# Moving the layer-norm centring and the second split residual from VectorE to GpSimd

A Trainium2 kernel in raw Bass, reviewed for correctness before it was run.

## The reference

~~~python
import numpy as np
import jax
import jax.numpy as jnp
def _softmax(x, axis=-1):
    return jax.nn.softmax(x, axis=axis)
def _gelu(x):
    return jax.nn.gelu(x, approximate=True)
def _silu(x):
    return jax.nn.silu(x)
def _sigmoid(x):
    return jax.nn.sigmoid(x)
def _layernorm(x, axis=-1, eps=1e-05):
    m = jnp.mean(x, axis=axis, keepdims=True)
    v = jnp.var(x, axis=axis, keepdims=True)
    return (x - m) / jnp.sqrt(v + eps)
def _scatter_add(tgt, idx, src, axis=0):
    return tgt.at[idx].add(src)
def _segment_sum(src, seg, n):
    return jax.ops.segment_sum(src, seg, n)
kernel_name = 'mk_gnn_preln_d2_gnn_r8_7b52c6'
def setup_inputs(seed: int=0):
    np.random.seed(seed)
    _w = jnp.asarray
    def _rec_inputs():
        import jax
        import jax.numpy as jnp
        _gk = jax.random.key(seed)
        x = -0.000202 + 1 * jax.random.normal(jax.random.fold_in(_gk, 1), (6250, 128), jnp.float32)
        src = jax.random.randint(jax.random.fold_in(_gk, 2), (100000,), 0, 6250, jnp.int32)
        dst = jnp.minimum((6250 * jax.random.uniform(jax.random.fold_in(_gk, 3), (100000,)) ** 2.0).astype(jnp.int32), 49999)
        _o = jnp.argsort(dst, stable=True)
        src = src[_o]
        dst = dst[_o]
        edge_attr_128 = -4.21973e-05 + 0.999841 * jax.random.normal(jax.random.fold_in(_gk, 11), (100000, 128), jnp.float32)
        return (x, src, dst, edge_attr_128)
    x, src, dst, edge_attr_128 = _rec_inputs()
    def _L0_gnn_setup():
        import jax, jax.numpy as jnp
        import numpy as np
        N = 6250
        E = 100000
        F_IN = 128
        H = 128
        def _sage_conv(x, src, dst, W_nbr, W_root, b):
            msgs = x[src]
            summed = jax.ops.segment_sum(msgs, dst, num_segments=N)
            deg = jax.ops.segment_sum(jnp.ones((src.shape[0], 1), x.dtype), dst, num_segments=N)
            agg = summed / jnp.maximum(deg, 1.0)
            return agg @ W_nbr + x @ W_root + b
        key = jax.random.key(seed)
        ks = jax.random.split(key, 8)
        s = 1.0 / np.sqrt(F_IN)
        sh = 1.0 / np.sqrt(H)
        return {'x': jax.random.normal(ks[0], (N, F_IN), dtype=jnp.float32), 'edge_index': jax.random.randint(ks[1], (2, E), 0, N, dtype=jnp.int64), 'W1_nbr': jax.random.normal(ks[2], (F_IN, H), dtype=jnp.float32) * s, 'W1_root': jax.random.normal(ks[3], (F_IN, H), dtype=jnp.float32) * s, 'b1': jnp.zeros((H,), dtype=jnp.float32), 'W2_nbr': jax.random.normal(ks[4], (H, H), dtype=jnp.float32) * sh, 'W2_root': jax.random.normal(ks[5], (H, H), dtype=jnp.float32) * sh, 'b2': jnp.zeros((H,), dtype=jnp.float32)}
    _L0_gnn_all = _L0_gnn_setup()
    _L0_gnn_in = {k: v for k, v in _L0_gnn_all.items() if k in ('W1_nbr', 'W1_root', 'b1', 'W2_nbr', 'W2_root', 'b2')}
    del _L0_gnn_all
    def _L1_gnn_setup():
        import jax, jax.numpy as jnp
        import numpy as np
        BN_EPS = 1e-05
        key = jax.random.key(seed)
        k1, k2, k3, k4 = jax.random.split(key, 4)
        N, E, H, ED = (12500, 75000, 128, 128)
        node_feats = jax.random.normal(k1, (N, H), dtype=jnp.float32)
        edge_feats = jax.random.normal(k2, (E, ED), dtype=jnp.float32)
        W = jax.random.normal(k3, (2 * H, 2 * H + ED), dtype=jnp.float32) * 0.05
        b = jnp.zeros((2 * H,), dtype=jnp.float32)
        gamma = jnp.ones((2 * H,), dtype=jnp.float32)
        beta = jnp.zeros((2 * H,), dtype=jnp.float32)
        edge_index = jax.random.randint(k4, (2, E), 0, N, dtype=jnp.int64)
        return {'node_feats': node_feats, 'edge_feats': edge_feats, 'W': W, 'b': b, 'gamma': gamma, 'beta': beta, 'edge_index': edge_index}
    _L1_gnn_all = _L1_gnn_setup()
    _L1_gnn_in = {k: v for k, v in _L1_gnn_all.items() if k in ('W', 'b', 'gamma', 'beta')}
    del _L1_gnn_all
    return {'x': x, 'src': src, 'dst': dst, 'edge_attr_128': edge_attr_128, 'L0_gnn_W1_nbr': _L0_gnn_in['W1_nbr'], 'L0_gnn_W1_root': _L0_gnn_in['W1_root'], 'L0_gnn_b1': _L0_gnn_in['b1'], 'L0_gnn_W2_nbr': _L0_gnn_in['W2_nbr'], 'L0_gnn_W2_root': _L0_gnn_in['W2_root'], 'L0_gnn_b2': _L0_gnn_in['b2'], 'L1_gnn_W': _L1_gnn_in['W'], 'L1_gnn_b': _L1_gnn_in['b'], 'L1_gnn_gamma': _L1_gnn_in['gamma'], 'L1_gnn_beta': _L1_gnn_in['beta']}
def reference(x, src, dst, edge_attr_128, L0_gnn_W1_nbr, L0_gnn_W1_root, L0_gnn_b1, L0_gnn_W2_nbr, L0_gnn_W2_root, L0_gnn_b2, L1_gnn_W, L1_gnn_b, L1_gnn_gamma, L1_gnn_beta):
    import jax
    import jax.numpy as jnp
    def _L0_gnn_ref(x, edge_index, W1_nbr, W1_root, b1, W2_nbr, W2_root, b2):
        import jax, jax.numpy as jnp
        import numpy as np
        N = 6250
        E = 100000
        F_IN = 128
        H = 128
        def _sage_conv(x, src, dst, W_nbr, W_root, b):
            msgs = x[src]
            summed = jax.ops.segment_sum(msgs, dst, num_segments=N)
            deg = jax.ops.segment_sum(jnp.ones((src.shape[0], 1), x.dtype), dst, num_segments=N)
            agg = summed / jnp.maximum(deg, 1.0)
            return agg @ W_nbr + x @ W_root + b
        src, dst = (edge_index[0], edge_index[1])
        h = jax.nn.relu(_sage_conv(x, src, dst, W1_nbr, W1_root, b1))
        out = _sage_conv(h, src, dst, W2_nbr, W2_root, b2)
        return out
    def _L1_gnn_ref(node_feats, edge_feats, W, b, gamma, beta, edge_index):
        import jax, jax.numpy as jnp
        import numpy as np
        BN_EPS = 1e-05
        H = node_feats.shape[1]
        src = edge_index[0]
        dst = edge_index[1]
        z = jnp.concatenate([node_feats[src], node_feats[dst], edge_feats], axis=1)
        z = z @ W.T + b
        mean = jnp.mean(z, axis=0)
        var = jnp.mean(jnp.square(z - mean), axis=0)
        z = (z - mean) * jax.lax.rsqrt(var + BN_EPS) * gamma + beta
        msg = jax.nn.sigmoid(z[:, :H]) * jax.nn.softplus(z[:, H:])
        agg = jnp.zeros_like(node_feats).at[src].add(msg)
        return node_feats + agg
    edge_index = jnp.stack([src, dst])
    h = jnp.maximum(_layernorm(x, axis=-1), 0.0)
    x = x + _L0_gnn_ref(h, edge_index, L0_gnn_W1_nbr, L0_gnn_W1_root, L0_gnn_b1, L0_gnn_W2_nbr, L0_gnn_W2_root, L0_gnn_b2)
    h = jnp.maximum(_layernorm(x, axis=-1), 0.0)
    x = x + _L1_gnn_ref(h, edge_attr_128, L1_gnn_W, L1_gnn_b, L1_gnn_gamma, L1_gnn_beta, edge_index)
    return x
_drawn_inputs = setup_inputs
def setup_inputs(seed=0):
    import zlib
    import numpy as np
    out = dict(_drawn_inputs(seed))
    spreads = {'L0_gnn_b1': (0.0, 0.316),
     'L0_gnn_b2': (0.0, 0.305),
     'L1_gnn_b': (0.0, 0.8),
     'L1_gnn_gamma': (1.0, 0.2),
     'L1_gnn_beta': (0.0, 0.1)}
    factors = {}
    for name, (base, spread) in spreads.items():
        noise = np.random.default_rng([zlib.crc32(name.encode()), seed]).standard_normal(out[name].shape)
        drawn = base * np.exp(spread * noise) if base else spread * noise
        out[name] = jnp.asarray(drawn.astype(out[name].dtype))
    for name, factor in factors.items():
        out[name] = (out[name] * factor).astype(out[name].dtype)
    return out
~~~

## The kernel before

This version passed the check below.

Parts that the change does not touch are left out, as marked.

~~~python
import concourse.bass as bass
from concourse import mybir
from contextlib import ExitStack
def build_gnn(nc, x, src_cols, dst_cols, src_rows, dst_rows, edge_t, w1n, w1r, w2n, w2r, b1, b2,
              wab, wc, lb, gamma_beta, out, edges):
    F32, BF16, I32, I16 = mybir.dt.float32, mybir.dt.bfloat16, mybir.dt.int32, mybir.dt.int16
    ALU = mybir.AluOpType
    ACT = mybir.ActivationFunctionType
    AX = mybir.AxisListType
    ds = bass.ds
    P = 128
    NP, F = x.shape
    NT = NP // P
    NB = 7
    NI = NT // NB
    GT = 4
    GE = GT * P
    NG = edge_t.shape[0]
    TILES = NG * GT
    E = edges
    SL = 4
    ITER = NG // SL
    ACC_OF = [n % 5 for n in range(SL * GT - 1)] + [5]
    ACCS = max(ACC_OF) + 1
    H2 = 2 * F
    F3 = 3 * F
    EPS = 1e-5
    SUBS = [(0, 3), (3, 5), (5, 7)]
    CH = len(SUBS) * NI
    assert NI * NB == NT and ITER * SL == NG and NG % 4 == 0 and NT == ITER
    HALF = NG // 2
    ctx = ExitStack()
    with ctx:
        def sb(name, shape, dt=F32):
            return ctx.enter_context(nc.sbuf_tensor(name, shape, dt))
        def dram(name, shape, dt=F32):
            return nc.dram_tensor(name, shape, dt).ap()
        def sem(name):
            return ctx.enter_context(nc.semaphore(name))
# ... lines 40 to 46 left out
        X = sb("X", [P, NT, F])
        H = sb("H", [P, NT, F])
        Q = sb("Q", [P, 3, NT, H2], BF16)
# ... lines 50 to 55 left out
        WAB = sb("WAB", [P, 2 * H2])
        WC = sb("WC", [P, H2])
        B1, B2 = sb("B1", [P, F]), sb("B2", [P, F])
        LB = sb("LB", [P, 2])
        GB = sb("GB", [P, 4])
# ... lines 61 to 74 left out
        ARENA = 11776
        arena = sb("arena", [P, ARENA])
        q_space = Q[:].rearrange("p a b c -> p (a b c)").bitcast(F32)
        def carve(space, at, *shape, dt=F32):
            n = 1
            for d in shape:
                n *= d
            w = n if dt in (F32, I32) else n // 2
            assert at + w <= space.shape[1], (at, w)
            v = space[:, at:at + w]
# ... lines 85 to 91 left out
        AGG, _ = carve(arena, 0, NT, F + 1)
# ... lines 93 to 108 left out
        gw_i, a = carve(q_space, a, 2, dt=I32)
        zero, a = carve(q_space, a, F)
        stat, a = carve(q_space, a, 6, NT)
        o_s, a = carve(q_space, a, 2, NB * F)
        rest, a = carve(q_space, a, 3, NB * F)
        parts, _ = carve(q_space, a, 5, NB * F3, dt=BF16)
        a = a + 3 * NB * F3 // 2
        rows, a = carve(q_space, a, SL * GT, F3, dt=BF16)
        onehot, a = carve(q_space, a, 2, GE, dt=BF16)
        s16, a = carve(q_space, a, 2, GE, dt=I16)
        junk, a = carve(q_space, a, 2, P)
        hs, a = carve(q_space, a, F)
        hst, a = carve(q_space, a, F)
        zin, a = carve(q_space, 0, SL, 2 * GE)
        soft, a = carve(q_space, a, SL, 2 * GE)
        s16b, a = carve(q_space, a, SL, GE, dt=I16)
        msg_t, a = carve(q_space, a, 2, GE)
        msg, a = carve(q_space, a, 2, GE)
        same, a = carve(q_space, a, 2, GE)
        drow, a = carve(q_space, a, SL, GE)
        fin, a = carve(q_space, 0, 3, ACCS * NB * F)
        PS = ctx.enter_context(nc.psum_tensor("PS", [P, 8, 512], F32))
        ps_agg = PS[:, 0, 0:F + 1]
        def banks(n):
            return PS[:, n:n + 2, :].rearrange("p a b -> p (a b)")[:, 0:NB * F]
        def bc(ap, n):
            return ap.unsqueeze(2).to_broadcast([ap.shape[0], ap.shape[1], n])
        def rep(ap, n):
            return ap.unsqueeze(1).to_broadcast([ap.shape[0], n, ap.shape[1]])
        class Sems:
            pass
        def ring(name, n):
            return [sem(f"{name}{k}") for k in range(n)]
        def split_sems(k, name):
            k.source = sem(f"{name}_source")
            k.part, k.rest = ring(f"{name}_part", 3), ring(f"{name}_rest", 2)
            k.stored = ring(f"{name}_stored", 5)
        def norm_sems(k, name):
            k.centred, k.squared = sem(f"{name}_centred"), sem(f"{name}_squared")
            k.squares_used = sem(f"{name}_squares_used")
            k.var, k.root = sem(f"{name}_var"), sem(f"{name}_root")
        in_idx, in_x, in_w = sem("in_idx"), ring("in_x", NI), sem("in_w")
        iota_done, consts = sem("iota_done"), sem("consts")
        natural_ready = sem("natural_ready")
        natural_stored, words_in = sem("natural_stored"), sem("words_in")
        zero_ready, acc_zeroed = sem("zero_ready"), sem("acc_zeroed")
        wait_done = sem("wait_done")
        floats_ready = sem("floats_ready")
        chain = sem("dve_chain")
        ln = Sems()
        split_sems(ln, "ln")
        norm_sems(ln, "ln")
        agg_zeroed = sem("agg_zeroed")
        idx_ready, rows_landed = ring("idx_ready", SL), ring("rows_landed", SL)
        conv, node = [], []
        for c in range(2):
            k = Sems()
            k.onehot_ready, k.sum_ready = sem(f"conv{c}_onehot_ready"), sem(f"conv{c}_sum_ready")
            k.sum_added, k.counted = sem(f"conv{c}_sum_added"), sem(f"conv{c}_counted")
            k.s16_landed = ring(f"conv{c}_s16_landed", 2)
            k.group_done, k.finished = sem(f"conv{c}_group_done"), sem(f"conv{c}_finished")
            conv.append(k)
            n = Sems()
            n.product = sem(f"node{c}_product")
            if c == 0:
                split_sems(n, "node0")
            else:
                norm_sems(n, "node1")
                n.x_ready, n.h_ready, n.stored = sem("node1_x_ready"), sem("node1_h_ready"), sem("node1_stored")
            n.root_staged, n.root_turned = sem(f"root{c}_staged"), sem(f"root{c}_turned")
            n.root_lhs, n.root_product, n.root_done = (
                sem(f"root{c}_lhs"), sem(f"root{c}_product"), sem(f"root{c}_done"))
            node.append(n)
        pq = Sems()
        pq.turned, pq.evicted, pq.product = sem("pq_turned"), sem("pq_evicted"), sem("pq_product")
        pq.p_ready, pq.p_stored = sem("pq_p_ready"), ring("pq_p_stored", 2)
        pq.part, pq.rest = ring("pq_part", 3), ring("pq_rest", 2)
        p1 = Sems()
        p1.oht_ready, p1.oht_used, p1.evicted = sem("pass1_oht_ready"), sem("pass1_oht_used"), sem("pass1_evicted")
# ... lines 188 to 231 left out
        def back(i, s, n):
            i, s = (i, s - n) if s >= n else (i - 1, s - n + SL)
            if isinstance(i, int) and not 0 <= i < ITER:
                return None
            return i, s
        def rows_of(tab, i):
# ... lines 238 to 242 left out
        def square(tab, g):
            return tab[ds(g, 1)].rearrange("a p e -> (a p) e")
        def node_tiles(t, i):
            return t[:, i * NB:(i + 1) * NB, :].rearrange("p a b -> p (a b)")
        def as_tiles(ap):
            return ap.rearrange("p (a b) -> p a b", b=F)
        def part(i, j):
            return parts[:, i % 5, :].rearrange("p (a b) -> p a b", b=F3)[:, :, j * F:(j + 1) * F]
        def pq_tiles(c):
# ... lines 252 to 266 left out
        def _(sp):
# ... lines 268 to 286 left out
            def store_parts(k, tab):
                for i in range(NI):
                    sp.wait_ge(k.part[2], i + 1)
                    sp.dma_start(rows_of(tab, i), parts[:, i % 5, :].rearrange("p (j f) -> p j f", f=F3)
                                 ).then_inc(k.stored[i % 5], 16)
            def load_src(c):
                with sp.Fori(0, ITER) as i:
# ... lines 294 to 297 left out
                    if c == 0:
                        zero_rows(i)
            store_parts(ln, h_tab[0])
            sp.wait_ge(zero_ready, 1)
            for k in range(ACCS):
                sp.dma_start(acc_tab[k][NP:NP + P, :], zero).then_inc(acc_zeroed, 16)
            load_src(0)
            store_parts(node[0], h_tab[1])
            load_src(1)
            for i in range(NI):
                sp.wait_ge(node[1].x_ready, i + 1)
                sp.dma_start(rows_of(acc_tab[0], i), X[:, i * NB:(i + 1) * NB, :]).then_inc(node[1].stored, 16)
            for i in range(NI + 1):
                if i < NI:
                    sp.wait_ge(node[1].h_ready, i + 1)
                    sp.dma_start(rows_of(acc_tab[1], i), H[:, i * NB:(i + 1) * NB, :]).then_inc(node[1].stored, 16)
                if i >= 1:
                    sp.wait_ge(pq.p_ready, len(SUBS) * i)
# ... lines 316 to 320 left out
            all_stored(sp, pq.p_stored)
            sp.wait_ge(pq.part[2], CH)
            sp.sem_inc(p1.z_free, 2)
            for s in range(SL):
                load_edges(s, s)
            def edges_in_z_out(i, s):
                g, q, n = i * SL + s, s % 2, i * 2 + s // 2
                if not (isinstance(i, int) and i == ITER - 1):
                    sp.wait_ge(p1.done, g + SL + 1)
                    load_edges(g + SL, s)
# ... lines 331 to 347 left out
                    g = i * SL + s
                    sp.wait_ge(p2.soft_ready, g + 1)
                    sp.wait_ge(p2.same_ready, g + 1)
                    sp.dma_start(zin[:, s, :], square(z_tab, g)).then_inc(p2.z_in[s], 16)
                    sp.dma_start(s16b[:, s, :], row16(src16_tab, g)).then_inc(p2.z_in[s], 16)
            def store_out(i):
                q = i % 3
                sp.wait_ge(fin_step, (ACCS - 1) * (i + 1))
                sp.dma_start(runs_of(out, i), fin[:, q, 0:NB * F]).then_inc(fin_out[q], 16)
            for k in range(ACCS):
                sp.wait_ge(p2.scattered[k], 16 * ITER * ACC_OF.count(k))
            for i in range(NI):
                q = i % 3
                if i >= 3:
                    sp.wait_ge(fin_out[q], 16 * (i // 3))
                for k in range(ACCS):
                    sp.dma_start(fin[:, q, k * NB * F:(k + 1) * NB * F], runs_of(acc_tab[k], i)).then_inc(fin_in[q], 16)
                if i >= 1:
                    store_out(i - 1)
            store_out(NI - 1)
            all_stored(sp, fin_out)
        @block.gpsimd
        def _(pool):
            nc.gpsimd.iota(iota_i[:], pattern=[[1, F]], base=0, channel_multiplier=0).then_inc(iota_done, 1)
            nc.gpsimd.iota(win_i[:, 0, :], pattern=[[-P, NT]], base=0, channel_multiplier=0).then_inc(iota_done, 1)
            nc.gpsimd.iota(win_i[:, 1, :], pattern=[[P, NT]], base=0, channel_multiplier=1).then_inc(iota_done, 1)
            nc.gpsimd.memset(zero, 0.0).then_inc(zero_ready, 1)
            nc.gpsimd.memset(ones[:], 1.0)
            nc.gpsimd.memset(ones_bf[:], 1.0)
            nc.gpsimd.memset(AGG, 0.0).then_inc(agg_zeroed, 1)
            def gather_all(n, table, buf, width):
                with pool.Fori(0, ITER) as i:
                    for s in range(SL):
                        pool.wait_ge(idx_ready[s], i + (n * ITER + 1))
                        pool.sem_inc(wait_done, 1)
                        for t in range(s * GT, s * GT + GT):
                            nc.gpsimd.indirect_dma_start(buf[:, t, 0:width], None, table,
                                                         bass.IndirectOffsetOnAxis(idx_slot[:, t:t + 1], 0)
                                                         ).then_inc(rows_landed[s], 16)
            all_stored(pool, ln.stored)
            gather_all(0, h_tab[0], rows, F3)
            pool.wait_ge(node[0].part[0], NI)
            nc.gpsimd.memset(AGG, 0.0).then_inc(agg_zeroed, 1)
            all_stored(pool, node[0].stored)
            gather_all(1, h_tab[1], rows, F3)
            all_stored(pool, pq.p_stored)
            gather_all(2, p_tab, prow, H2)
            def scatter(i, s):
                g = i * SL + s
                pool.wait_ge(p2.drow_ready, g + 3)
                if s == 1 and not isinstance(i, int):
                    pool.wait_ge(p2.scattered[ACCS - 1], i * 16)
                for k in range(GT):
                    n = s * GT + k
                    acc = ACC_OF[n]
                    before = ACC_OF[:n].count(acc)
                    if not isinstance(i, int) or before:
                        pool.wait_ge(p2.scattered[acc], (i * ACC_OF.count(acc) + before) * 16)
                    pool.sem_inc(p2.drow_free if k == GT - 1 else wait_done, 1)
                    nc.gpsimd.indirect_dma_start(acc_tab[acc], bass.IndirectOffsetOnAxis(idx_slot[:, n:n + 1], 0),
                                                 drow[:, s, k * F:(k + 1) * F], None,
                                                 compute_op=ALU.add).then_inc(p2.scattered[acc], 16)
            pool.wait_ge(node[1].stored, 16 * 2 * NI)
            pool.sem_inc(p2.drow_free, SL - 2)
            for s in range(SL):
                scatter(0, s)
            with pool.Fori(1, ITER) as i:
                for s in range(SL):
                    scatter(i, s)
        @block.scalar
        def _(act):
            act.wait_ge(in_idx, 64)
            nc.scalar.copy(dr16[0:HALF], dr_i[0:HALF]).then_inc(natural_ready, 1)
            nc.scalar.copy(sr16[0:HALF], sr_i[0:HALF]).then_inc(natural_ready, 1)
            nc.scalar.copy(src_f[:], src_i[:])
            nc.scalar.copy(dst_f[:], dst_i).then_inc(floats_ready, 1)
            def put_idx(table, g, s, signal):
                return nc.scalar.copy(idx_slot[:, s * GT:(s + 1) * GT], table[:, ds(g * GT, GT)]).then_inc(signal, 1)
            def squares(k):
                for i in range(NI):
                    act.wait_ge(k.centred, i + 1)
                    if i >= 2:
                        act.wait_ge(k.squares_used, i - 1)
                    nc.scalar.activation(o_s[:, i % 2, :], node_tiles(H, i), ACT.Square).then_inc(k.squared, 1)
                act.wait_ge(k.var, 1)
                nc.scalar.activation(stat[:, 3, :], stat[:, 2, :], ACT.Sqrt).then_inc(k.root, 1)
            def split(k, relu_of=None):
                for i in range(NI + 2):
                    if i < NI:
                        act.wait_ge(k.source, i + 1)
                        if i >= 5:
                            act.wait_ge(k.stored[i % 5], 16 * (i // 5))
                        out = part(i, 0)
                        if relu_of is None:
                            nc.scalar.copy(out, as_tiles(node_tiles(H, i))).then_inc(k.part[0], 1)
                        else:
                            nc.scalar.activation(node_tiles(H, i), relu_of[:, i % 2, :], ACT.Relu)
                            nc.scalar.activation(out, as_tiles(relu_of[:, i % 2, :]), ACT.Relu).then_inc(k.part[0], 1)
                    for j in (1, 2):
                        if 0 <= i - j < NI:
                            act.wait_ge(k.rest[j - 1], i - j + 1)
                            nc.scalar.copy(part(i - j, j), as_tiles(rest[:, (i - j) % 3, :])).then_inc(k.part[j], 1)
            squares(ln)
            split(ln)
            for c in range(2):
                k, n = conv[c], node[c]
                for s in range(SL):
                    put_idx(src_i, s, s, idx_ready[s])
                def conv_step(i, last=False):
                    for s in range(SL):
# ... lines 458 to 463 left out
                        act.wait_ge(k.group_done, i * SL + s + 1)
                        if not last:
                            put_idx(src_i, (i + 1) * SL + s, s, idx_ready[s])
                        if s == 1:
                            act.wait_ge(n.root_turned, i + 2)
                            nc.scalar.copy(hst, PS[:, 2, 0:F]).then_inc(n.root_lhs, 1)
                        elif s == 3:
                            act.wait_ge(n.root_product, i + 1)
                            act.sem_inc(wait_done, 1)
                            nc.scalar.copy((H if c == 0 else X)[:, ds(i, 1), :].rearrange("p a f -> p (a f)"),
                                           PS[:, 3, 0:F]).then_inc(n.root_done, 1)
                with act.Fori(0, ITER - 1) as i:
                    conv_step(i)
                conv_step(ITER - 1, last=True)
                if c == 0:
                    split(n, relu_of=o_s)
                else:
                    squares(n)
            def turned_h(i):
# ... lines 483 to 486 left out
            def second_part(c):
                act.wait_ge(pq.rest[0], c + 1)
                nc.scalar.copy(q_part(c, 1), q_rest(c)).then_inc(pq.part[1], 1)
            turned_h(0)
            for c in range(CH):
                i, (j0, j1) = c // len(SUBS), SUBS[c % len(SUBS)]
                act.wait_ge(pq.product, c + 1)
                if i >= 2 and j0 == 0:
                    act.wait_ge(pq.p_stored[i % 2], 16 * (i // 2))
                nc.scalar.copy(p_s[:, i % 2, j0 * H2:j1 * H2].rearrange("p (j f) -> p j f", f=H2), pq_bank(c, 0)
                               ).then_inc(pq.p_ready, 1)
                nc.scalar.copy(q_part(c, 0), pq_bank(c, 1)).then_inc(pq.part[0], 1)
                if j0 == 0 and i + 1 < NI:
                    turned_h(i + 1)
                if c >= 1:
# ... lines 502 to 510 left out
            all_stored(act, pq.p_stored)
            act.wait_ge(pq.part[2], CH)
            act.sem_inc(p1.evicted, 2)
            for s in range(SL):
# ... lines 515 to 528 left out
                act.wait_ge(p2.act_step, g + 1)
                nc.scalar.activation(soft[:, s, :], soft[:, s, :], ACT.Ln, bias=1.0).then_inc(p2.ln_ready, 1)
            def gate(i, s):
                g = i * SL + s
                act.wait_ge(p2.soft_ready, g + SL + 1)
                nc.scalar.activation(soft[:, s, 0:GE], soft[:, s, 0:GE], ACT.Exp, scale=-1.0
                                     ).then_inc(p2.gate_ready, 1)
            def take_msg(i, s):
                g, q = i * SL + s, s % 2
                act.wait_ge(p2.turned, g + 3)
                act.wait_ge(p2.merged, g + 1)
                nc.scalar.copy(msg[:, q, :], PS[:, 2 + q, :]).then_inc(p2.msg_ready, 1)
            def take_sums(i, s):
                g = i * SL + s
                act.wait_ge(p2.merged, g + 3)
                act.wait_ge(p2.drow_free, g + 1)
                nc.scalar.copy(drow[:, s, :], PS[:, 4 + s % 2, :])
                put_idx(scat_i, g, s, p2.drow_ready)
            def pass2(i, s):
                for n, stage in ((0, softened), (1, gate), (3, take_msg), (4, take_sums)):
                    at = back(i, s, n)
                    if at:
                        stage(*at)
            nc.scalar.preload_act_table_set("natural_log_exp_and_others")
            act.wait_ge(norm.ready, 1)
            act.sem_inc(p2.msg_ready, 2)
            act.sem_inc(p2.drow_ready, 2)
            in_turn(act, 4, pass2)
        @block.vector
        def _(dve):
            v = nc.vector
            step = stepper(dve, chain)
            dve.wait_ge(iota_done, 3)
            step(v.tensor_copy(iota[:], iota_i[:]))
            step(v.tensor_copy(wneg[:], win_i[:, 0, :]))
            step(v.tensor_copy(wpos[:], win_i[:, 1, :]))
            step(v.tensor_scalar(ident[:], iota[:], wpos[:, 0:1], None, ALU.is_equal))
            v.tensor_scalar(lower[:], iota[:], wpos[:, 0:1], None, ALU.is_lt).then_inc(consts, 1)
            def split(k, combine=None):
                for i in range(NI + 2):
                    if combine and i < NI:
                        combine(i)
                    for j in (0, 1):
                        n = i - j - (1 if combine else 0)
                        if not 0 <= n < NI:
                            continue
                        dve.wait_ge(k.part[j], n + 1)
                        if j == 0 and n >= 3:
                            dve.wait_ge(k.part[2], n - 2)
                        if j == 1:
                            dve.wait_ge(k.rest[0], n + 1)
                        v.tensor_tensor(as_tiles(rest[:, n % 3, :]),
                                        as_tiles(rest[:, n % 3, :] if j else node_tiles(H, n)), part(n, j),
                                        ALU.subtract).then_inc(k.rest[j], 1)
            def inverse_root(step, var, root, inv, tmp):
                step(v.reciprocal(inv, root))
                step(v.tensor_tensor(tmp, inv, inv, ALU.mult))
                step(v.tensor_tensor(tmp, tmp, var, ALU.mult))
                step(v.tensor_scalar(tmp, tmp, -0.5, 1.5, ALU.mult, ALU.add))
                step(v.tensor_tensor(inv, inv, tmp, ALU.mult))
            def row_sum(i):
                return v.tensor_reduce(stat[:, 0, i * NB:(i + 1) * NB], X[:, i * NB:(i + 1) * NB, :], AX.X, ALU.add)
            def layer_norm(k, out_ready):
                step(v.tensor_scalar(stat[:, 1, :], stat[:, 0, :], -1.0 / F, None, ALU.mult))
                for i in range(NI + 1):
                    if i < NI:
                        t = slice(i * NB, (i + 1) * NB)
                        v.tensor_tensor(H[:, t, :], X[:, t, :], bc(stat[:, 1, t], F), ALU.add).then_inc(k.centred, 1)
                    if i >= 1:
                        dve.wait_ge(k.squared, i)
                        v.tensor_reduce(stat[:, 0, (i - 1) * NB:i * NB], as_tiles(o_s[:, (i - 1) % 2, :]), AX.X, ALU.add
                                        ).then_inc(k.squares_used, 1)
                dve.wait_ge(k.squares_used, NI)
                v.tensor_scalar(stat[:, 2, :], stat[:, 0, :], 1.0 / F, EPS, ALU.mult, ALU.add).then_inc(k.var, 1)
                dve.wait_ge(k.root, 1)
                inverse_root(step, stat[:, 2, :], stat[:, 3, :], stat[:, 4, :], stat[:, 5, :])
                for i in range(NI):
                    t = slice(i * NB, (i + 1) * NB)
                    v.scalar_tensor_tensor(H[:, t, :], H[:, t, :], 0.0, bc(stat[:, 4, t], F), ALU.max, ALU.mult
                                           ).then_inc(out_ready, 1)
                    yield i
            for i in range(NI):
                dve.wait_ge(in_x[i], 16)
                step(row_sum(i))
            dve.wait_ge(in_idx, 64)
            d = dr_i[0:HALF]
            step(v.tensor_reduce(gmn_i[0:HALF], d, AX.X, ALU.min))
            step(v.tensor_reduce(gmx_i[0:HALF], d, AX.X, ALU.max))
            step(v.tensor_scalar(gmn_i[0:HALF], gmn_i[0:HALF], 7, None, ALU.logical_shift_right))
            step(v.tensor_scalar(gmx_i[0:HALF], gmx_i[0:HALF], 7, None, ALU.logical_shift_right))
            v.scalar_tensor_tensor(gw_i[0:HALF], gmn_i[0:HALF], 64.0, gmx_i[0:HALF], ALU.mult, ALU.add
                                   ).then_inc(natural_ready, 1)
            for i in layer_norm(ln, ln.source):
                pass
            split(ln)
            def add_sums(k, n, w):
                dve.wait_ge(k.sum_ready, n)
                dve.wait_ge(k.sum_added, n)
                a = AGG[:, ds(w, 1), :].rearrange("p a b -> p (a b)")
                v.tensor_tensor(a, a, ps_agg, ALU.add).then_inc(k.sum_added, 1)
            def sum_by_window(k, g, pair, before):
                lo, hi = windows(dve, g)
                with dve.Fori(lo, hi) as w:
                    n, w = tick(dve, pair), window(w)
                    v.scalar_tensor_tensor(onehot[:, ds(n % 2, 1), :].rearrange("p a (t b) -> p (a t) b", b=P),
                                           bc(dst_f[:, ds(g * GT, GT)], P), wneg[:, ds(w, 1)],
                                           rep(iota[:], GT), ALU.add, ALU.is_equal).then_inc(k.onehot_ready, 1)
                    add_sums(k, n, dve.snap(before, min_val=0, max_val=NT - 1))
                    dve.reg_mov(before, w)
            def count_repeats(k, g, j, i):
                dve.wait_ge(k.s16_landed[j], i * 16 + 16)
                for t in range(GT):
                    dve.wait_ge(k.counted, i * (2 * GT) + j * GT + t + 2 * GT - 1)
                    v.scalar_tensor_tensor(junk[:, t % 2, :], s16[:, j, t * P:(t + 1) * P],
                                           src_f[:, ds(g * GT + t, 1)], lower[:], ALU.is_equal, ALU.mult,
                                           accum_out=cnt[:, ds(g * GT + t, 1)]).then_inc(k.counted, 1)
            dve.wait_ge(natural_stored, 48)
            dve.wait_ge(words_in, 16)
            dve.wait_ge(floats_ready, 1)
            for c in range(2):
                k, n = conv[c], node[c]
                dve.wait_ge(agg_zeroed, c + 1)
                dve.sem_inc(k.sum_added, 1)
# ... lines 652 to 663 left out
                if c == 1:
                    dve.wait_ge(k.counted, (NG // 2 + 2) * GT)
                    big, _ = carve(q_space, 0, TILES)
                    step(v.tensor_scalar(bn[:, 0:1], wpos[:, 0:1], float(NP), None, ALU.add))
                    step(v.tensor_scalar(big, src_f[:], -1.0, bn[:, 0:1], ALU.mult, ALU.add))
                    step(v.tensor_scalar(cnt[:], cnt[:], 0.0, None, ALU.is_gt))
                    step(v.tensor_tensor(big, big, cnt[:], ALU.mult))
                    step(v.tensor_tensor(scat_i[:], big, src_f[:], ALU.add))
                dve.wait_ge(n.root_done, NT)
                if c == 0:
                    deg = AGG[:, :, F:F + 1].rearrange("p a b -> p (a b)")
                    step(v.tensor_scalar(stat[:, 0, :], deg, 1.0, None, ALU.max))
                    step(v.reciprocal(inv_deg[:], stat[:, 0, :]))
                def combine(i):
                    t = slice(i * NB, (i + 1) * NB)
                    dve.wait_ge(n.product, i + 1)
                    if c == 0 and i >= 2:
                        dve.wait_ge(n.part[0], i - 1)
                    o = as_tiles(o_s[:, i % 2, :])
                    step(v.tensor_tensor(o, as_tiles(banks(4 + i % 2 * 2)), bc(inv_deg[:, t], F), ALU.mult))
                    if c == 0:
                        v.tensor_tensor(o, o, H[:, t, :], ALU.add).then_inc(n.source, 1)
                    else:
                        v.tensor_tensor(X[:, t, :], o, X[:, t, :], ALU.add).then_inc(n.x_ready, 1)
                        dve.wait_ge(n.x_ready, i + 1)
                        step(row_sum(i))
                if c == 0:
                    split(n, combine)
            for i in range(NI):
                combine(i)
            def rests(c):
                if c < CH:
                    dve.wait_ge(pq.part[0], c + 1)
                    if c >= 2:
                        dve.wait_ge(pq.part[2], c - 1)
                    v.tensor_tensor(q_rest(c), pq_bank(c, 1), q_part(c, 0), ALU.subtract).then_inc(pq.rest[0], 1)
                if c >= 1:
                    dve.wait_ge(pq.part[1], c)
                    dve.wait_ge(pq.rest[0], c)
                    v.tensor_tensor(q_rest(c - 1), q_rest(c - 1), q_part(c - 1, 1), ALU.subtract
                                    ).then_inc(pq.rest[1], 1)
                    dve.wait_ge(pq.rest[1], c)
                    v.tensor_copy(q_part(c - 1, 2), q_rest(c - 1)).then_inc(pq.part[2], 1)
            for i in layer_norm(node[1], node[1].h_ready):
                if i >= 2:
                    for c in range(len(SUBS)):
# ... lines 710 to 712 left out
            def onehot_by_window(i, s, pair):
                lo, hi = windows(dve, i * SL + s)
                dve.wait_ge(p1.edges_landed[s], i * 32 + 32)
                with dve.Fori(lo, hi) as w:
                    m, w = tick(dve, pair), window(w)
                    dve.wait_ge(p1.oht_used, m)
                    v.tensor_scalar(oht[:, ds(m % 2, 1), :].rearrange("p a e -> p (a e)"), d16[:, s, :], wpos[:, ds(w, 1)], None, ALU.is_equal
                                    ).then_inc(p1.oht_ready, 1)
            def finish_z(g, q, valid=GE):
# ... lines 722 to 724 left out
                v.tensor_tensor(zb[:, q, :], zt[:, q, :], PS[:, 4 + 2 * q:6 + 2 * q, :].rearrange("p a b -> p (a b)"),
                                ALU.add).then_inc(p1.z_ready, 1)
                dve.wait_ge(p1.z_ready, g + 3)
                for h in range(2):
                    ins = v.bn_stats(stats[:, h, ds(g, 1), :].rearrange("p a b -> p (a b)"),
                                     zb[:, q, h * GE:h * GE + valid])
                ins.then_inc(p1.stats_done, 1)
            dve.wait_ge(pq.part[2], CH)
            all_stored(dve, pq.p_stored)
            dve.sem_inc(p1.z_ready, 2)
# ... lines 735 to 737 left out
            def pass1(i, s):
# ... lines 739 to 741 left out
                if at:
                    g = at[0] * SL + at[1]
                    finish_z(g, at[1] % 2, E - g * GE if isinstance(g, int) and g == NG - 1 else GE)
            in_turn(dve, 1, pass1)
            dve.wait_ge(p1.stats_done, NG + 2)
# ... lines 747 to 749 left out
            mv = bn[:, 0:4].rearrange("p (h k) -> p k h", k=2)
            v.tensor_scalar(bn[:, 4:6], mv[:, 1, :], EPS, None, ALU.add).then_inc(norm.var, 1)
            dve.wait_ge(norm.root, 1)
            inverse_root(nst, bn[:, 4:6], bn[:, 6:8], bn[:, 14:16], bn[:, 16:18])
            nst(v.tensor_tensor(bn[:, 8:10], bn[:, 14:16], GB[:, 0:2], ALU.mult))
            nst(v.tensor_tensor(bn[:, 18:20], mv[:, 0, :], bn[:, 8:10], ALU.mult))
            nst(v.tensor_tensor(bn[:, 10:12], GB[:, 2:4], bn[:, 18:20], ALU.subtract))
            nst(v.tensor_scalar(bn[:, 12:13], bn[:, 8:9], -1.0, None, ALU.mult))
            v.tensor_scalar(bn[:, 13:14], bn[:, 10:11], -1.0, None, ALU.mult).then_inc(norm.ready, 1)
            def take_z(i, s):
                g = i * SL + s
                dve.wait_ge(p2.z_in[s], i * 32 + 32)
                v.tensor_scalar(zin[:, s, 0:GE], zin[:, s, 0:GE], bn[:, 12:13], bn[:, 13:14], ALU.mult, ALU.add
                                ).then_inc(p2.dve_step, 1)
                v.tensor_scalar(zin[:, s, GE:2 * GE], zin[:, s, GE:2 * GE], bn[:, 9:10], bn[:, 11:12],
                                ALU.mult, ALU.add).then_inc(p2.dve_step, 1)
                dve.wait_ge(p2.dve_step, g * 2 + 2)
                v.tensor_scalar(soft[:, s, :].bitcast(I32), zin[:, s, :].bitcast(I32), 0x7FFFFFFF, None,
                                ALU.bitwise_and).then_inc(p2.abs_ready, 1)
            def soften(i, s):
# ... lines 770 to 773 left out
            def message(i, s):
                g, q = i * SL + s, s % 2
                dve.wait_ge(p2.merged, g + 1)
                v.tensor_tensor(same[:, q, :].rearrange("p (a b) -> p a b", b=P),
                                s16b[:, s, :].rearrange("p (a b) -> p a b", b=P),
                                bc(src_f[:, ds(g * GT, GT)], P), ALU.is_equal).then_inc(p2.same_ready, 1)
                dve.wait_ge(p2.gate_ready, g + 1)
                dve.wait_ge(p2.turned, g + 1)
# ... lines 782 to 801 left out
        def _(pe):
# ... lines 803 to 809 left out
            for c in range(2):
# ... lines 811 to 848 left out
                for i in range(NI):
                    if i >= 2:
                        pe.wait_ge(node[0].source if c == 0 else node[1].x_ready, i - 1)
                    for j in range(NB):
                        ins = mm(place(4 + i % 2 * 2, j), AGG[:, i * NB + j, 0:F], wn[:], start=True, stop=True)
                    ins.then_inc(n.product, 1)
            def turn_h(i):
                pe.wait_ge(node[1].h_ready, i + 1)
                if i >= 1:
                    pe.wait_ge(pq.evicted, i)
# ... lines 859 to 862 left out
            for c in range(CH):
# ... lines 864 to 867 left out
                if c >= 2:
                    pe.wait_ge(pq.rest[0], c - 1)
                for j in range(j0, j1):
                    bank = PS[:, 2 + 3 * (c % 2) + j - j0, :]
                    ins = mm(bank, ht[:, i % 2, j * F:(j + 1) * F], WAB[:], start=True, stop=True)
                ins.then_inc(pq.product, 1)
            pe.wait_ge(pq.part[2], CH)
            pe.sem_inc(p1.done, SL)
            pe.sem_inc(p1.oht_used, 2)
# ... lines 877 to 929 left out
def kernel(x, src, dst, edge_attr_128, L0_gnn_W1_nbr, L0_gnn_W1_root, L0_gnn_b1, L0_gnn_W2_nbr,
# ... lines 931 to 935 left out
    P, GE = 128, 512
    N, F = x.shape
    E = src.shape[0]
    NP = -(-N // P) * P
    NG = -(-E // GE)
    EP = NG * GE
# ... lines 942 to 961 left out
    args = {n: nc.dram_tensor(f"in_{n}", a.shape, mybir.dt.from_np(a.dtype), kind="ExternalInput").ap()
            for n, a in arrays.items()}
    out = nc.dram_tensor("out", (NP, F), mybir.dt.float32, kind="ExternalOutput").ap()
# ... lines 965 to 968 left out
~~~

## The change

The change takes elementwise work off VectorE in the two layer-norm phases and in the three-way bf16 splits of the node features. GpSimd now subtracts the row mean (`centre`) once VectorE has signalled it through the new `mean` semaphore. GpSimd also computes the second residual of each split (`last_rests`) between ScalarE's second and third bf16 parts. VectorE keeps the square sums, the scaling and the first residual, so the three engines work as a pipeline.

~~~diff
--- before.py
+++ after.py
@@ -144,8 +144,9 @@
             k.part, k.rest = ring(f"{name}_part", 3), ring(f"{name}_rest", 2)
             k.stored = ring(f"{name}_stored", 5)
         def norm_sems(k, name):
             k.centred, k.squared = sem(f"{name}_centred"), sem(f"{name}_squared")
+            k.mean = sem(f"{name}_mean")
             k.squares_used = sem(f"{name}_squares_used")
             k.var, k.root = sem(f"{name}_var"), sem(f"{name}_root")
         in_idx, in_x, in_w = sem("in_idx"), ring("in_x", NI), sem("in_w")
         iota_done, consts = sem("iota_done"), sem("consts")
@@ -383,14 +384,29 @@
                         for t in range(s * GT, s * GT + GT):
                             nc.gpsimd.indirect_dma_start(buf[:, t, 0:width], None, table,
                                                          bass.IndirectOffsetOnAxis(idx_slot[:, t:t + 1], 0)
                                                          ).then_inc(rows_landed[s], 16)
+            def centre(k):
+                pool.wait_ge(k.mean, 1)
+                for i in range(NI):
+                    t = slice(i * NB, (i + 1) * NB)
+                    nc.gpsimd.tensor_tensor(H[:, t, :], X[:, t, :], bc(stat[:, 1, t], F), ALU.add
+                                            ).then_inc(k.centred, 1)
+            def last_rests(k):
+                for i in range(NI):
+                    pool.wait_ge(k.part[1], i + 1)
+                    r = as_tiles(rest[:, i % 3, :])
+                    nc.gpsimd.tensor_tensor(r, r, part(i, 1), ALU.subtract).then_inc(k.rest[1], 1)
+            centre(ln)
+            last_rests(ln)
             all_stored(pool, ln.stored)
             gather_all(0, h_tab[0], rows, F3)
             pool.wait_ge(node[0].part[0], NI)
             nc.gpsimd.memset(AGG, 0.0).then_inc(agg_zeroed, 1)
+            last_rests(node[0])
             all_stored(pool, node[0].stored)
             gather_all(1, h_tab[1], rows, F3)
+            centre(node[1])
             all_stored(pool, pq.p_stored)
             gather_all(2, p_tab, prow, H2)
             def scatter(i, s):
                 g = i * SL + s
@@ -564,23 +580,18 @@
             step(v.tensor_copy(wpos[:], win_i[:, 1, :]))
             step(v.tensor_scalar(ident[:], iota[:], wpos[:, 0:1], None, ALU.is_equal))
             v.tensor_scalar(lower[:], iota[:], wpos[:, 0:1], None, ALU.is_lt).then_inc(consts, 1)
             def split(k, combine=None):
-                for i in range(NI + 2):
+                for i in range(NI + 1):
                     if combine and i < NI:
                         combine(i)
-                    for j in (0, 1):
-                        n = i - j - (1 if combine else 0)
-                        if not 0 <= n < NI:
-                            continue
-                        dve.wait_ge(k.part[j], n + 1)
-                        if j == 0 and n >= 3:
+                    n = i - (1 if combine else 0)
+                    if 0 <= n < NI:
+                        dve.wait_ge(k.part[0], n + 1)
+                        if n >= 3:
                             dve.wait_ge(k.part[2], n - 2)
-                        if j == 1:
-                            dve.wait_ge(k.rest[0], n + 1)
-                        v.tensor_tensor(as_tiles(rest[:, n % 3, :]),
-                                        as_tiles(rest[:, n % 3, :] if j else node_tiles(H, n)), part(n, j),
-                                        ALU.subtract).then_inc(k.rest[j], 1)
+                        v.tensor_tensor(as_tiles(rest[:, n % 3, :]), H[:, n * NB:(n + 1) * NB, :], part(n, 0),
+                                        ALU.subtract).then_inc(k.rest[0], 1)
             def inverse_root(step, var, root, inv, tmp):
                 step(v.reciprocal(inv, root))
                 step(v.tensor_tensor(tmp, inv, inv, ALU.mult))
                 step(v.tensor_tensor(tmp, tmp, var, ALU.mult))
@@ -588,17 +599,13 @@
                 step(v.tensor_tensor(inv, inv, tmp, ALU.mult))
             def row_sum(i):
                 return v.tensor_reduce(stat[:, 0, i * NB:(i + 1) * NB], X[:, i * NB:(i + 1) * NB, :], AX.X, ALU.add)
             def layer_norm(k, out_ready):
-                step(v.tensor_scalar(stat[:, 1, :], stat[:, 0, :], -1.0 / F, None, ALU.mult))
-                for i in range(NI + 1):
-                    if i < NI:
-                        t = slice(i * NB, (i + 1) * NB)
-                        v.tensor_tensor(H[:, t, :], X[:, t, :], bc(stat[:, 1, t], F), ALU.add).then_inc(k.centred, 1)
-                    if i >= 1:
-                        dve.wait_ge(k.squared, i)
-                        v.tensor_reduce(stat[:, 0, (i - 1) * NB:i * NB], as_tiles(o_s[:, (i - 1) % 2, :]), AX.X, ALU.add
-                                        ).then_inc(k.squares_used, 1)
+                v.tensor_scalar(stat[:, 1, :], stat[:, 0, :], -1.0 / F, None, ALU.mult).then_inc(k.mean, 1)
+                for i in range(NI):
+                    dve.wait_ge(k.squared, i + 1)
+                    v.tensor_reduce(stat[:, 0, i * NB:(i + 1) * NB], as_tiles(o_s[:, i % 2, :]), AX.X, ALU.add
+                                    ).then_inc(k.squares_used, 1)
                 dve.wait_ge(k.squares_used, NI)
                 v.tensor_scalar(stat[:, 2, :], stat[:, 0, :], 1.0 / F, EPS, ALU.mult, ALU.add).then_inc(k.var, 1)
                 dve.wait_ge(k.root, 1)
                 inverse_root(step, stat[:, 2, :], stat[:, 3, :], stat[:, 4, :], stat[:, 5, :])
~~~

## The check

The check is the build for the chip, then a run in the instruction-level simulator with its race detector on. The run must end, and the outputs must be finite and agree with the reference within bounds. The ways it can end:

A. it passes
B. a data race: two accesses to the same memory (SBUF, PSUM or DRAM) that nothing orders, a PSUM bank conflict among them
C. a semaphore race: a wait that different increments can meet, or an increment or clear that is not ordered with a wait and can change what the wait sees
D. deadlock or hang: instructions wait on each other for ever, whether the build finds the cycle, the simulator stops, or the run times out
E. NaN or inf turns up in an output or on the way
F. wrong values: finite, but they differ from the reference by more than the check allows
G. a read of memory that was never written or still holds another tile's data, or an access out of bounds
H. the build refuses the kernel: no space, an operand or instruction that the hardware rules do not allow, or a check of the builder such as low-precision accumulation
I. the chip stops the program with an error

## The review, before the run

Sizes: `NP` = 6272, so `NT` = 49, `NB` = 7 and `NI` = 7.

**`centre(ln)`: safe.** VectorE waits for each `in_x[i]` and chains the row sums. It then writes `stat[:, 1, :]` with `.then_inc(k.mean, 1)`, and GpSimd waits `k.mean`. `centred` gets 7 increments from GpSimd alone. ScalarE's `squares` waits `centred`, and VectorE waits `squared` up to 7. VectorE's in-place scaling of `H` is therefore ordered after GpSimd's writes and ScalarE's reads.

**`centre(node[1])`: safe.**
- VectorE has waited `root_done` up to `NT`, so the earlier uses of `H` in the second convolution are closed.
- The new `X` is ordered by `x_ready` and the chained `row_sum` before `mean`.
- GpSimd finishes reading `stat[:, 1]` before any `h_ready`, so the later writes into `Q`, whose storage `stat` shares, cannot overtake it.

**`last_rests(ln)`: safe.**
- `rest` goes from VectorE (`rest[0]`) to ScalarE (`part[1]`), then to GpSimd (`rest[1]`) and back to ScalarE (`part[2]`).
- VectorE reuses a slot only after `k.part[2]` reaches `n - 2`, which matches the ring of 3.
- The ring of 5 in `parts` is closed by `stored`, which follows `part[2]`.
- GpSimd has no earlier wait that depends on this split.

**Operands.** All GpSimd operands are in SBUF, and no PSUM is touched. Shapes match the former VectorE ones. Each partition reads only its own data, so the lack of ordering between Q7 cores does not matter. Two more semaphores should fit. The arithmetic is the same subtraction.

**`last_rests(node[0])`: the place that deserves the least trust.** GpSimd's program order is:

`pool.wait_ge(node[0].part[0], NI)`
`nc.gpsimd.memset(AGG, 0.0)...`
`last_rests(node[0])`

GpSimd starts the residuals only after ScalarE has produced all 7 first parts. ScalarE's `split(n, relu_of=o_s)` interleaves the three parts in one in-order stream:

- Trip 0 writes part(0,0), so `part[0]` = 1.
- Trip 1 writes part(1,0), so `part[0]` = 2. It then waits `rest[0]` ≥ 1, which VectorE supplies, and writes part(0,1).
- Trip 2 writes part(2,0), so `part[0]` = 3, and writes part(1,1). With j = 2 it then executes `act.wait_ge(k.rest[j - 1], i - j + 1)`, which is `rest[1]` ≥ 1.

After the change, the only increment of `node[0].rest[1]` in the code shown is in `last_rests(node[0])`. VectorE's j = 1 branch, which used to supply it, is gone. GpSimd is held at `part[0]` ≥ 7 while the count is 3. ScalarE cannot raise the count until `rest[1]` moves. This is a two-engine cycle that no timing can avoid.

The other engines stop behind it:
- VectorE reaches i = 4, finishes `combine(4)` and waits `part[0]` ≥ 4.
- SP waits `node[0].part[2]` ≥ 1 in `store_parts`.
- PE runs out of freed PSUM banks, because `node[0].source` stops.

In the earlier version this GpSimd wait was harmless, since it guarded only the `AGG` memset and nothing in the split depended on GpSimd. Placing `last_rests(node[0])` before the wait would break the cycle: the memset would still follow `part[0]` = 7, and `agg_zeroed` is needed only by the second convolution.

No race appears before this point. The ln phase and the first convolution are ordered as above, so the run should reach the second split and stop there.

Chances: A 2%, B 3%, C 1%, D 91%, E 0.5%, F 0.5%, G 0.5%, H 1%, I 0.5%.

Forecast: D

## The result

The version deadlocked.

~~~text
DeadlockException: Deadlock detected!
simulate(): machine quiescent with 22 timeline(s) still parked — deadlock:
  core 0 I-1161: parked on SemWait { wait: SyncWait { sync_type: semaphore, id: 159, ant_name: Some("node0_rest1"), wait_mode: sem_ge_imm, wait_value: Some(1), wait_reg: None }, receive_overhead_ns: 8 }
  core 0 I-1163: parked on DeviceAcquire { device: Engine { engine: Activation, component: WAIT_STAGE }, role: OTHER, parts: DeviceParts { mask: 65535, mode: 0 } }
  core 0 I-1164: parked on DeviceAcquire { device: Engine { engine: Activation, component: WAIT_STAGE }, role: OTHER, parts: DeviceParts { mask: 65535, mode: 0 } }
  core 0 I-1166: parked on DeviceAcquire { device: Engine { engine: Activation, component: WAIT_STAGE }, role: OTHER, parts: DeviceParts { mask: 65535, mode: 0 } }
  core 0 I-1168: parked on DeviceAcquire { device: Engine { engine: Activation, component: WAIT_STAGE }, role: OTHER, parts: DeviceParts { mask: 65535, mode: 0 } }
  core 0 I-1170: parked on DeviceAcquire { device: Engine { engine: Activation, component: WAIT_STAGE }, role: OTHER, parts: DeviceParts { mask: 65535, mode: 0 } }
  core 0 I-1171: parked on DeviceAcquire { device: Engine { engine: Activation, component: WAIT_STAGE }, role: OTHER, parts: DeviceParts { mask: 65535, mode: 0 } }
  core 0 I-1173: parked on DeviceAcquire { device: Engine { engine: Activation, component: WAIT_STAGE }, role: OTHER, parts: DeviceParts { mask: 65535, mode: 0 } }
  core 0 I-1175: parked on DeviceAcquire { device: Engine { engine: Activation, component: WAIT_STAGE }, role: OTHER, parts: DeviceParts { mask: 65535, mode: 0 } }
  core 0 I-140: parked on SemWait { wait: SyncWait { sync_type: semaphore, id: 157, ant_name: Some("node0_part2"), wait_mode: sem_ge_imm, wait_value: Some(1), wait_reg: None }, receive_overhead_ns: 0 }
  core 0 I-2200: parked on SemWait { wait: SyncWait { sync_type: semaphore, id: 155, ant_name: Some("node0_part0"), wait_mode: sem_ge_imm, wait_value: Some(4), wait_reg: None }, receive_overhead_ns: 11 }
  core 0 I-5319: parked on SemWait { wait: SyncWait { sync_type: semaphore, id: 141, ant_name: Some("rows_landed0"), wait_mode: sem_ge_reg, wait_value: None, wait_reg: Some("PE_tmp_3994") }, receive_overhead_ns: 12 }
  core 0 I-626: parked on SemWait { wait: SyncWait { sync_type: semaphore, id: 155, ant_name: Some("node0_part0"), wait_mode: sem_ge_imm, wait_value: Some(7), wait_reg: None }, receive_overhead_ns: 35 }
  core 0 I-628: parked on DeviceAcquire { device: Engine { engine: Pool, component: WAIT_STAGE }, role: OTHER, parts: DeviceParts { mask: 65535, mode: 0 } }
[cut]
~~~

## The repair

A later version passed the same check. Against the failing version:

~~~diff
--- before.py
+++ after.py
@@ -394,21 +394,21 @@
             def last_rests(k):
                 for i in range(NI):
                     pool.wait_ge(k.part[1], i + 1)
                     r = as_tiles(rest[:, i % 3, :])
                     nc.gpsimd.tensor_tensor(r, r, part(i, 1), ALU.subtract).then_inc(k.rest[1], 1)
             centre(ln)
             last_rests(ln)
             all_stored(pool, ln.stored)
             gather_all(0, h_tab[0], rows, F3)
+            last_rests(node[0])
             pool.wait_ge(node[0].part[0], NI)
             nc.gpsimd.memset(AGG, 0.0).then_inc(agg_zeroed, 1)
-            last_rests(node[0])
             all_stored(pool, node[0].stored)
             gather_all(1, h_tab[1], rows, F3)
             centre(node[1])
             all_stored(pool, pq.p_stored)
             gather_all(2, p_tab, prow, H2)
             def scatter(i, s):
                 g = i * SL + s
                 pool.wait_ge(p2.drow_ready, g + 3)
                 if s == 1 and not isinstance(i, int):
~~~

## Why

**The fault.** The change moved the only increments of `node[0].rest[1]` from VectorE to GpSimd's `last_rests(node[0])`. It placed that call behind a wait which needs the split to be far ahead already:

`pool.wait_ge(node[0].part[0], NI)`
`nc.gpsimd.memset(AGG, 0.0).then_inc(agg_zeroed, 1)`
`last_rests(node[0])`

**The cycle, in code order.** GpSimd is one in-order stream. Its wait for `part[0]` ≥ 7 stands before every `rest[1]` increment of this split. ScalarE's `split(n, relu_of=o_s)` interleaves the three parts in one in-order stream:

- Trip 0 writes part(0, 0), so `part[0]` = 1.
- Trip 1 writes part(1, 0), so `part[0]` = 2. It waits `rest[0]` ≥ 1, then writes part(0, 1).
- Trip 2 writes part(2, 0), so `part[0]` = 3, then part(1, 1). At j = 2 it executes `act.wait_ge(k.rest[j - 1], i - j + 1)`, which is `rest[1]` ≥ 1.

The first `part[0]` increment of trip 3 comes after that wait. ScalarE therefore waits for GpSimd's first residual, while GpSimd waits for a seventh first part when only three exist. No timing breaks this.

**The message.** `node0_rest1` with `wait_value: Some(1)` is ScalarE. The Activation entries on `WAIT_STAGE` are queued behind it. `node0_part0` with 7 is GpSimd. The other parked waits follow from these two:

- `node0_part0` with 4 is VectorE. At i = 4 it finishes `combine(4)`, whose own wait needs `part[0]` ≥ 3, and then waits for n + 1 = 4.
- `node0_part2` with 1 is SP, at the first wait of `store_parts(node[0], h_tab[1])`.
- `rows_landed0`, with a register named `PE_tmp_3994`, is PE. `combine(4)` had raised `source` to 5, and PE's last product trip needs only `i - 1` = 5. PE thus finished all seven product trips and went on. In code order the next gathers are `gather_all(1, ...)`, which stands after GpSimd's blocked wait. PE's own wait line is among the lines left out, so this placing is inferred.

The version before had the same GpSimd wait and passed. There, nothing in the split depended on GpSimd, and VectorE's j = 1 branch raised `rest[1]`.

**The repair.** It moves one line: `last_rests(node[0])` now stands before the `part[0]` wait. GpSimd's trip i then waits only for `part[1]` ≥ i + 1. ScalarE supplies that in its trip i + 1, at j = 1. In the same trip, its j = 2 wait asks only for `rest[1]` ≥ i, which GpSimd's earlier trips have given. The chain moves one block at a time.

This is a cure, because the cyclic dependency is gone. The `memset` is still guarded. When `last_rests` ends, `part[1]` has reached 7, and ScalarE writes each first part before its second part, so `part[0]` is 7 already. The wait is then already met. The `memset` comes later than it might have, but in the code shown this second `agg_zeroed` increment is awaited at the head of the second convolution on VectorE, which itself follows the split.

`centre`, the `mean` semaphore, `last_rests(ln)` and the shortened VectorE `split` are the same in the failing and the passing version, so none of them causes the fault by itself. `last_rests(ln)` is harmless because the only wait that precedes it in GpSimd's stream is the one in `centre(ln)`, and that needs nothing from the split.

**Not settled.** Nothing shown tells whether the change made the kernel faster. The failing run never reached `centre(node[1])`. Among the runs shown, only the pass of the later version vouches for it.

## On a chip

A chip would hang too: each engine runs its own instruction stream and blocks at its semaphore wait, and no other engine in the code shown raises `node[0].rest[1]`. This rests on the code and on the Trainium skill's page "Debugging Trainium Hangs", which names an unsatisfiable set of semaphore waits among the usual causes of kernel hangs; it was not run on a chip.

## The review in hindsight

The forecast and its cause were right. The deciding step was to count ScalarE's interleaved stream to trip 2, find `part[0]` at 3 before the `rest[1]` ≥ 1 wait, and set that against GpSimd's earlier wait for 7. The places named for ScalarE, GpSimd, VectorE and SP match the parked waits, and the proposed move is the repair that passed.

One downstream claim was wrong: "PE runs out of freed PSUM banks, because `node[0].source` stops." The count was not carried through. `combine(4)` is the fifth combine, so `source` stops at 5. PE's wait in its last trip, i = 6, is `i - 1` = 5, so PE is not held there for good. It goes on and parks on `rows_landed0`. The VectorE bullet in the same list, "finishes `combine(4)`", already held the number needed. The forecast did not depend on this.

## What to carry to other kernels

When a pipeline stage moves to another engine, read everything that stands before it in that engine's in-order stream. A wait that was harmless while the engine was a bystander can close a cycle once the engine must feed the pipeline. For each such wait, count how far the producer gets before it needs the moved stage's first increment: here it reached 3 and the wait asked for 7. Where a wait for the whole of a pipeline stage stands before the engine's own part in that pipeline, check that the stage can finish without that part. If it cannot, the wait cannot stay before the part: moving it after the part, with what the wait guards still behind it, is one cure.
